# A change to a kernel

A Trainium2 kernel in raw Bass. Each change is traced through the code before it is run; then its result is given, and at the end why.

## The inputs

From the reference program:

~~~python
kernel_name = 'mk_decoder_preln_d1_seqx_r8_05e152'
~~~

The reference program's inputs, by name, type and shape:

~~~text
x: float32 [32, 128, 128]
ctx_1024: float32 [32, 128, 128]
L0_attn_w_qkv: float32 [384, 128]
L0_attn_w_out: float32 [128, 128]
L0_xattn_Wq: float32 [128, 128]
L0_xattn_bq: float32 [128]
L0_xattn_Wk: float32 [128, 128]
L0_xattn_bk: float32 [128]
L0_xattn_Wv: float32 [128, 128]
L0_xattn_bv: float32 [128]
L0_xattn_Wo: float32 [128, 128]
L0_xattn_bo: float32 [128]
L0_ffn_gate_w: float32 [128, 8]
L0_ffn_w1: float32 [8, 128, 512]
L0_ffn_w2: float32 [8, 512, 128]
~~~

## The kernel

This version passes the check below. Parts that the changes do not touch are left out, as marked.

~~~python
import math
import numpy as np
import concourse.bass as bass
from concourse import mybir
P = 128
B = 32
HEADS, HD = 16, 8
BLK = 32
NBLK = P // BLK
G = 4
NG = HEADS // G
WIN = 2 * BLK
PAIRS = HEADS // 2
VC = 2 * HD + 2
SELF_WINDOW, CROSS_WINDOW = 32, 16
SCALE = 1.0 / math.sqrt(HD)
EPS = 1e-5
MASKED = -1e30
E, F, TOPK = 8, 512, 2
FC = F // P
TOKENS = B * P
CAP = TOKENS + P
ROW = P + 4
SLOTS = (TOKENS * TOPK + E * (P - 1)) // P
U = 8
BLOCKS = -(-SLOTS // U) * U
C_IDENT = 0
C_COS = C_IDENT + P
C_SIN = C_COS + 2 * P
C_MASKS = C_SIN + 2 * P
C_HEAD = C_MASKS + 2 * WIN
C_GROUP = C_HEAD + G
C_BEFORE = C_GROUP + NG
C_IOTA = C_BEFORE + P
C_ROWNO = C_IOTA + E
C_REGION = C_ROWNO + 1
C_BLOCKNO = C_REGION + E
C_END = C_BLOCKNO + BLOCKS
KEYS_OF = [(0, None), (0, 1), (2, 1), (2, 3)]
BLOCK_ORDER = (0, 2, 1, 3)
# ... lines 41 to 53 left out
        for slot in range(2):
# ... lines 55 to 73 left out
def build(nc, x_in, ctxT_in, consts_in, wself_in, wcross_in, cols_in, rows_in, gate_in, w1_in, w2_in, out, parts=3):
    from contextlib import ExitStack
    F32, BF16, I32, U32 = mybir.dt.float32, mybir.dt.bfloat16, mybir.dt.int32, mybir.dt.uint32
    ALU, ACT, AX = mybir.AluOpType, mybir.ActivationFunctionType, mybir.AxisListType
    ctx = ExitStack()
    with ctx:
        def sb(name, shape, dt=F32):
            return ctx.enter_context(nc.sbuf_tensor(name, shape, dt))
        def pb(name):
            return ctx.enter_context(nc.psum_tensor(name, [P, 512], F32))
        def sem(name):
            return ctx.enter_context(nc.semaphore(name))
        sent = nc.dram_tensor("sent_rows", [(E + 1) * CAP, ROW], F32, kind="Internal").ap()
        results = nc.dram_tensor("expert_results", [TOPK * TOKENS, P], F32, kind="Internal").ap()
        x = sb("x", [P, B * P])
        consts = sb("consts", [P, C_END])
        wself = sb("wself", [P, 6 * P])
        wcross = sb("wcross", [P, 4 * P])
        cols = sb("cols", [P, 2])
        rows = sb("rows", [P, 2 * P])
        gate = sb("gate", [P, E])
        w1 = sb("w1", [P, E * F])
        w2 = sb("w2", [P, E * F])
        ident_bf = sb("ident_bf", [P, P], BF16)
        minus_ident_bf = sb("minus_ident_bf", [P, P], BF16)
        masks_bf = sb("masks_bf", [P, 2 * WIN], BF16)
        ones_bf = sb("ones_bf", [P, P], BF16)
        before_bf = sb("before_bf", [P, P], BF16)
# ... lines 102 to 110 left out
        turned_cos = sb("turned_cos", [P, 2, P])
        turned_sin = sb("turned_sin", [P, 2, P])
        qk = sb("qk", [P, 2, P])
        q_groups = sb("q_groups", [P, NG, P])
        k_heads = sb("k_heads", [P, G, P + BLK])
        shift = sb("shift", [P, HEADS], BF16)
        probs = sb("probs", [P, HEADS * WIN])
        probsT = sb("probsT", [P, PAIRS, P])
        values = sb("values", [P, 4, NBLK, PAIRS, VC])
        inv_sum = sb("inv_sum", [P, PAIRS, 2])
        att = sb("att", [P, P])
        attT = sb("attT", [P, P])
        p_scores = [pb("p_scores0"), pb("p_scores1")]
        p_probsT = [pb("p_probsT0"), pb("p_probsT1")]
        p_qk, p_v, p_att, p_misc = pb("p_qk"), pb("p_v"), pb("p_att"), pb("p_misc")
# ... lines 126 to 140 left out
        slot_u = sb("slot_u", [P, 4, TOPK], U32)
        result_no = sb("result_no", [P, 2, TOPK])
        pad_row = sb("pad_row", [P, ROW])
        pad_f = sb("pad_f", [P, E + 1])
        pad_u = sb("pad_u", [P, E + 1], U32)
        count_i = sb("count_i", [P, E], I32)
        nblocks_i = sb("nblocks_i", [P, E], I32)
        nblocks = sb("nblocks", [P, E])
# ... lines 149 to 161 left out
        result_at = sb("result_at", [P, U], U32)
        p_gotT, p_hidden, p_y = [p_misc[:, 0:P], p_qk[:, 0:P]], p_scores, [p_att[:, 0:P], p_v[:, 0:P]]
        CH = 4
        back = sb("back", [P, 2, TOPK, CH, P])
        s_x = [sem(f"x_loaded{i}") for i in range(2)]
        s_w = sem("weights_loaded")
        s_moe_w = sem("expert_weights_loaded")
        s_const = sem("constants_made")
        s_zero = sem("buffers_cleared")
# ... lines 171 to 174 left out
        s_qkraw, s_rot, s_qk = sem("qk_in_psum"), sem("rotary_parts"), sem("qk_made")
        s_spread = sem("qk_spread")
        s_scores, s_max, s_shifted = sem("scores_made"), sem("max_made"), sem("scores_shifted")
        s_probs, s_pTraw, s_pT = sem("probs_made"), sem("probsT_in_psum"), sem("probsT_made")
# ... lines 179 to 186 left out
        s_pads, s_padsent, s_table, s_tab = sem("pads_made"), sem("pads_sent"), sem("table_steps"), sem("table_made")
        s_got = [sem(f"rows_got{i}") for i in range(U)]
        s_back = [sem(f"results_sent{i}") for i in range(U)]
        s_gTraw, s_gT, s_up, s_gelu = sem("gotT_in_psum"), sem("gotT_made"), sem("hidden_in_psum"), sem("hidden_made")
        s_w1_now, s_w2_now, s_down, s_y = sem("w1_copied"), sem("w2_copied"), sem("y_in_psum"), sem("y_weighted")
        s_read = [sem(f"results_read{i}") for i in range(2)]
        s_plain = sem("waits_standing_alone")
        s_sum, s_out = sem("results_added"), sem("out_written")
        block = ctx.enter_context(nc.Block())
        def cv(at, n):
            return consts[:, at:at + n]
        def x_of(n):
            return x[:, bass.ts(n, P)]
        ident = cv(C_IDENT, P)
        def key_step(j):
            first, second = KEYS_OF[j]
            at = BLOCK_ORDER.index(first)
            return at, (NBLK if second is None else BLOCK_ORDER.index(second)) - at
        def pair_of_blocks(tile, j):
            at, step = key_step(j)
            n = tile.ndim if hasattr(tile, "ndim") else 2
            if n == 2:
                v = tile.rearrange("p (b k) -> p b k", k=BLK)
                return v[:, at:at + step + 1:step, :]
            v = tile.rearrange("p h (b k) -> p h b k", k=BLK)
            return v[:, :, at:at + step + 1:step, :]
        FIRST = -5
        TURN = 4
        SPAN = [(2, B), (8, B + 5)]
        def steps(eng, kind, step):
            loop_from, last = SPAN[kind]
            turns = (B - 5 - loop_from) // TURN
            for c in range(FIRST, loop_from):
                step(0, c)
            with eng.Fori(0, turns) as h:
                for c in range(loop_from, loop_from + TURN):
                    step(h, c)
            for c in range(loop_from + TURN * turns, last + 1):
                step(0, c)
        def runs(h, c, lead):
            return not isinstance(h, int) or 0 <= c + lead < B
        def wait(eng, s, value):
            if not isinstance(value, int) or value > 0:
                eng.wait_ge(s, value)
        def plain(eng):
            eng.sem_inc(s_plain, 1)
        @block.sync
        def _(sp):
            xv = x_in.rearrange("b s d -> s b d")
            xs = x[:, :].rearrange("p (b d) -> p b d", d=P)
            sp.dma_start(consts[:, :], consts_in).then_inc(s_w, 16)
            sp.dma_start(xs[:, 0:4, :], xv[:, 0:4, :]).then_inc(s_x[0], 16)
            sp.dma_start(wself[:, :], wself_in).then_inc(s_w, 16)
            sp.dma_start(wcross[:, :], wcross_in).then_inc(s_w, 16)
            sp.dma_start(cols[:, :], cols_in).then_inc(s_w, 16)
            sp.dma_start(rows[:, :], rows_in.partition_broadcast(P)).then_inc(s_w, 16)
            sp.dma_start(gate[:, :], gate_in).then_inc(s_w, 16)
            for b in (4, 11, 18, 25):
                sp.dma_start(xs[:, b:b + 7, :], xv[:, b:b + 7, :]).then_inc(s_x[1], 16)
            sp.dma_start(w1[:, :], w1_in).then_inc(s_moe_w, 16)
            sp.dma_start(w2[:, :], w2_in).then_inc(s_moe_w, 16)
            for slot in range(2):
                sp.dma_start(ctxT[:, slot, :], ctxT_in[slot]).then_inc(s_ctx[slot], 16)
            if parts > 1:
              with sp.Fori(1, B // 2) as h:
                for slot in range(2):
                    sp.wait_ge(s_vraw, 2 * h + (B + slot - 1))
                    sp.dma_start(ctxT[:, slot, :], ctxT_in[bass.ds(2 * h + slot, 1)].rearrange("o p t -> (o p) t")).then_inc(s_ctx[slot], 16)
            if parts > 2:
                for slot in range(U):
                    sp.wait_ge(s_back[slot], 16 * BLOCKS // U)
                rv = results.rearrange("(n s) d -> s n d", s=P)
                ov = out.rearrange("b s d -> s b d")
                def read(t):
                    if t >= 2:
                        sp.wait_ge(s_sum, TOPK * (t - 1))
                    for k in range(TOPK):
                        sp.dma_start(back[:, t % 2, k, :, :], rv[:, k * B + t * CH:k * B + (t + 1) * CH, :]).then_inc(s_read[t % 2], 16)
                read(0)
                for t in range(B // CH):
                    if t + 1 < B // CH:
                        read(t + 1)
                    sp.wait_ge(s_sum, TOPK * (t + 1))
                    sp.dma_start(ov[:, t * CH:(t + 1) * CH, :], xs[:, t * CH:(t + 1) * CH, :]).then_inc(s_out, 16)
                sp.wait_ge(s_out, 16 * (B // CH))
            if parts < 3:
                sp.wait_ge(s_res, B * parts)
                sp.dma_start(out.rearrange("b s d -> s b d"), x[:, :].rearrange("p (b d) -> p b d", d=P)).then_inc(s_w, 16)
                sp.wait_ge(s_w, 16 * 7)
        def attention(kind):
            base = B * kind
            own = kind == 0
# ... lines 279 to 282 left out
            def pe_step(h, c):
                def at(lead):
                    return TURN * h + (c + lead)
                def count(lead):
                    return TURN * h + (c + lead + base)
                if runs(h, c, 1):
                    n = count(1)
                    for half in range(2):
                        wait(nc.tensor, s_probs, 2 * n - 1 + half)
                        nc.tensor.matmul(p_scores[half][:, :], ident_bf[:, :],
                                         masks_bf[:, kind * WIN:(kind + 1) * WIN].unsqueeze(1).to_broadcast([P, HEADS // 2, WIN]),
                                         start=True, stop=False, skip_group_check=True)
# ... lines 295 to 344 left out
                if runs(h, c, 2):
                    n = count(2)
                    wait(nc.tensor, s_v, n)
                    src = xnT[:, (c + 2) % 2, :] if own else ctxT[:, (c + 2) % 2, :]
                    for t, j in enumerate((1, 2, 3)):
                        at0, step = key_step(j)
                        for quarter in range(4):
                            pos = at0 + step * (quarter % 2)
                            mm = nc.tensor.matmul(p_v[quarter * BLK:(quarter + 1) * BLK, t * P:(t + 1) * P],
                                                  src[:, pos * BLK:(pos + 1) * BLK], wv, start=True, stop=True)
                    mm.then_inc(s_vraw, 1)
                if runs(h, c, 1):
                    n = count(1)
                    for half in range(2):
                        nc.tensor.wait_ge(s_max, 2 * n + 1 + half)
                        mm = nc.tensor.matmul(p_scores[half][:, :], minus_ident_bf[:, :],
                                              shift[:, half * 8:half * 8 + 8].unsqueeze(2).to_broadcast([P, 8, WIN]),
# ... lines 362 to 391 left out
            def act_step(h, c):
                def count(lead):
                    return TURN * h + (c + lead + base)
# ... lines 395 to 412 left out
                if runs(h, c, 1):
                    n = count(1)
                    for half in range(2):
                        nc.scalar.wait_ge(s_shifted, 2 * n + 1 + half)
                        wait(nc.scalar, s_pTraw, 2 * n - 1 + half)
                        nc.scalar.activation(probs[:, half * 512:half * 512 + 512], p_scores[half][:, :], ACT.Exp, scale=SCALE).then_inc(s_probs, 1)
                if runs(h, c, 3):
                    n = count(3)
                    nc.scalar.wait_ge(s_xTraw, n + 1)
# ... lines 422 to 429 left out
                def count(lead):
                    return TURN * h + (c + lead + base)
# ... lines 432 to 456 left out
            def dve_step(h, c):
                def at(lead):
                    return TURN * h + (c + lead)
                def count(lead):
                    return TURN * h + (c + lead + base)
                norm_now, norm3_now = runs(h, c, 4), not own and runs(h, c, -2)
                if runs(h, c, 1):
                    n = count(1)
                    for half in range(2):
                        nc.vector.wait_ge(s_scores, 2 * n + 1 + half)
                        wait(nc.vector, s_shifted, 2 * n - 1 + half)
                        nc.vector.tensor_reduce(shift[:, half * 8:half * 8 + 8],
                                                    p_scores[half][:, :].rearrange("p (h k) -> p h k", k=WIN), AX.X, ALU.max).then_inc(s_max, 1)
                if runs(h, c, -1):
                    n = count(-1)
                    nc.vector.wait_ge(s_proj, n + 1)
                    if not own:
                        nc.vector.wait_ge(s_bo, n - base + 1)
                    nc.vector.tensor_tensor(x_of(at(-1)), x_of(at(-1)), p_proj, ALU.add).then_inc(s_res, 1)
                if own and runs(h, c, 2):
                    n = count(2)
                    nc.vector.wait_ge(s_qkraw, n + 1)
                    wait(nc.vector, s_spread, n)
                    if True:
                        pq = p_qk[:, :].rearrange("p (t f k) -> p t f k", t=2, f=2)
                        nc.vector.tensor_tensor(turned_cos[:, :, :], pq[:, 0], cv(C_COS, 2 * P).rearrange("p (f k) -> p f k", f=2), ALU.mult)
                        nc.vector.tensor_tensor(turned_sin[:, :, :], pq[:, 1], cv(C_SIN, 2 * P).rearrange("p (f k) -> p f k", f=2), ALU.mult).then_inc(s_rot, 1)
                        nc.vector.wait_ge(s_rot, n + 1)
                        nc.vector.tensor_tensor(qk[:, :, :], turned_cos[:, :, :], turned_sin[:, :, :], ALU.add).then_inc(s_qk, 1)
                if norm_now or norm3_now:
                    n = count(4)
                    nc.vector.wait_ge(s_rstd, n + 1)
# ... lines 489 to 499 left out
                if runs(h, c, 2):
# ... lines 501 to 504 left out
                    if n_is_first(n):
                        nc.vector.wait_ge(s_zero, 3)
                    for t in range(2):
                        lo = t * WIN
                        for j0, j1, n_rows in ((1, NBLK, WIN), (0, 1, BLK)):
                            src_j = 0 if j0 == 0 else j0 - 1
                            src = p_v[lo:lo + n_rows, src_j * P:(src_j + j1 - j0) * P].rearrange(
                                "p (j m t d) -> p j m t d", m=PAIRS, t=2, d=HD)[:, :, :, t, :]
                            dst = values[lo:lo + n_rows, slot, j0:j1, :, t * HD:(t + 1) * HD]
                            if own:
                                a = nc.vector.tensor_copy(dst, src)
                            else:
                                bv = rows[lo:lo + n_rows, 0:P].rearrange("p (m t d) -> p m t d", t=2, d=HD)[:, :, t, :]
                                a = nc.vector.tensor_tensor(dst, src, bv.unsqueeze(1).to_broadcast([n_rows, j1 - j0, PAIRS, HD]), ALU.add)
                    a.then_inc(s_v, 1)
                if runs(h, c, 0):
                    n = count(0)
# ... lines 522 to 529 left out
                if runs(h, c, 5) or (not own and runs(h, c, -1)):
                    n = count(5)
                    wait(nc.vector, s_rstd, n)
                    if runs(h, c, 5):
                        plain(nc.vector)
                        nc.vector.bn_stats(stats[:, 0, :], x_of(at(5))).then_inc(s_stats, 1)
                    if not own and runs(h, c, -1):
                        nc.vector.wait_ge(s_res, count(-1) + 1)
# ... lines 538 to 548 left out
                if not own:
                    route_dve(h, c)
            return pe_step, act_step, pool_step, dve_step
        def n_is_first(n):
            return isinstance(n, int) and n == 0
        CHOOSE_STEPS, PLACE_STEPS = 6, 8
        def choosing(h, c):
            if c % 2 == 0 and runs(h, c, -4):
                return True, TURN // 2 * h + (c - 4) // 2
            return False, None
        def placing(h, c):
            if c % 2 == 1 and runs(h, c, -5):
                return True, TURN // 2 * h + (c - 5) // 2
            return False, None
# ... lines 563 to 582 left out
        def route_bank(eng, h, c):
            now, pair = choosing(h, c)
            if now:
                eng.wait_ge(s_choose, CHOOSE_STEPS * pair + 1)
            now, pair = placing(h, c)
            if now:
                eng.wait_ge(s_begun, pair + 1)
        def route_act(h, c):
            if runs(h, c, -2):
                n = TURN * h + (c - 2)
                nc.scalar.wait_ge(s_x3Traw, n + 1)
                wait(nc.scalar, s_gate, n)
                nc.scalar.copy(x3T[:, :], p_x3T).then_inc(s_x3T, 1)
        def fill_rows(h, c):
            if runs(h, c, -4):
                n = TURN * h + (c - 4)
                t = c % 4
                if not isinstance(h, int) or c - 4 >= 4:
                    nc.scalar.wait_ge(s_sent[t], 32 * h + 32 * ((c - 4) // 4))
                nc.scalar.wait_ge(s_xn3, n + 1)
                nc.scalar.copy(row[:, t, :, 0:P], xn3[:, t:t + 1, :].to_broadcast([P, TOPK, P])).then_inc(s_rows, 1)
        def ratio_act(h, c):
            now, pair = choosing(h, c)
            if now:
                nc.scalar.wait_ge(s_choose, CHOOSE_STEPS * pair + 3)
                wait(nc.scalar, s_place, PLACE_STEPS * pair - PLACE_STEPS + 4)
                for t in range(2):
                    a = nc.scalar.activation(ratio[:, t, :], top[:, t, 0:1], ACT.Exp, bias=top[:, t, 1:2], scale=-1.0)
                a.then_inc(s_ratio, 1)
        def route_pool(h, c):
            if runs(h, c, -6):
                t = (c - 6) % 4
                nc.gpsimd.wait_ge(s_slot, TURN // 2 * h + (c - 6) // 2 + 1)
                nc.gpsimd.wait_ge(s_rows, TURN * h + (c - 6) + 1)
                plain(nc.gpsimd)
                for k in range(TOPK):
                    nc.gpsimd.indirect_dma_start(out=sent, out_offset=bass.IndirectOffsetOnAxis(ap=slot_u[:, t, k:k + 1], axis=0),
                                                 in_=row[:, t, k, :], in_offset=None).then_inc(s_sent[t], 16)
        def route_dve_bank(h, c):
            V = nc.vector
# ... lines 623 to 634 left out
        def route_dve(h, c):
            V = nc.vector
            now, pair = choosing(h, c)
            if now:
                def done(op):
                    op.then_inc(s_choose, 1)
                def needs(j):
                    V.wait_ge(s_choose, CHOOSE_STEPS * pair + j)
                needs(1)
                wait(V, s_ratio, pair)
                plain(V)
                done(V.max(top[:, 0, :], logits[:, 0, :]))
                done(V.max(top[:, 1, :], logits[:, 1, :]))
                needs(3)
                plain(V)
                done(V.max_index(top_at[:, 0, :], top[:, 0, :], logits[:, 0, :]))
                done(V.max_index(top_at[:, 1, :], top[:, 1, :], logits[:, 1, :]))
                needs(5)
                done(V.tensor_copy(top_atf[:, :, :], top_at[:, :, 0:TOPK]))
                needs(6)
                wait(V, s_placed, pair)
                V.tensor_tensor(onehot[:, 0:2 * TOPK, :], cv(C_IOTA, E).unsqueeze(1).to_broadcast([P, 2 * TOPK, E]),
                                top_atf[:, :, :].rearrange("p t k -> p (t k)").unsqueeze(2).to_broadcast([P, 2 * TOPK, E]),
                                ALU.is_equal).then_inc(s_onehot, 1)
            now, pair = placing(h, c)
            if now:
                def done(op):
                    op.then_inc(s_place, 1)
                def needs(j):
                    V.wait_ge(s_place, PLACE_STEPS * pair + j)
                V.wait_ge(s_ratio, pair + 1)
                done(V.tensor_scalar(ratio1[:, :, :], ratio[:, :, :], 1.0, None, ALU.add))
                half = slice((c - 5) % 4, (c - 5) % 4 + 2)
                if not isinstance(h, int) or c - 5 >= 4:
                    for t in range(half.start, half.stop):
                        V.wait_ge(s_sent[t], 32 * h + 32 * ((c - 5) // 4))
                needs(2)
                done(V.reciprocal(row[:, half, 0, P:P + 1], ratio1[:, :, :]))
                needs(3)
                done(V.tensor_tensor(row[:, half, 1, P:P + 1], row[:, half, 0, P:P + 1], ratio[:, :, :], ALU.mult))
                needs(1)
                V.wait_ge(s_onehot, pair + 1)
                done(V.tensor_tensor(mine[:, :, :], place[:, :, :], onehot[:, 0:2 * TOPK, :], ALU.mult))
                done(V.tensor_copy(row[:, half, :, P + 1:P + 2].squeeze(3), result_no[:, :, :]))
                needs(5)
                done(V.tensor_reduce(slot_f[:, :], mine[:, :, :], AX.X, ALU.add))
                needs(6)
                done(V.tensor_scalar(result_no[:, :, :], result_no[:, :, :], float(2 * P), None, ALU.add))
                needs(8)
                V.tensor_copy(slot_u[:, half, :].rearrange("p t k -> p (t k)"), slot_f[:, :]).then_inc(s_slot, 1)
        def route_table():
            V = nc.vector
            count = [0]
            def chain(op):
                op.then_inc(s_table, 1)
                count[0] += 1
                V.wait_ge(s_table, count[0])
            taken = begin[:, :]
            V.wait_ge(s_begun, B // 2)
            chain(V.tensor_scalar(pad_f[:, 0:E], taken, consts[:, C_ROWNO:C_ROWNO + 1], None, ALU.add))
            chain(V.tensor_scalar(pad_f[:, E:E + 1], consts[:, C_ROWNO:C_ROWNO + 1], float(E * CAP), None, ALU.add))
            V.tensor_copy(pad_u[:, :], pad_f[:, :]).then_inc(s_pads, 1)
            chain(V.tensor_tensor(nblocks[:, :], taken, cv(C_REGION, E), ALU.subtract))
            chain(V.tensor_scalar(count_i[:, :], nblocks[:, :], float(P - 1), None, ALU.add))
            chain(V.tensor_scalar(nblocks_i[:, :], count_i[:, :], 7, None, ALU.arith_shift_right))
            chain(V.tensor_copy(ends[:, 0, :], nblocks_i[:, :]))
            for s_, step in enumerate((1, 2, 4)):
                V.tensor_copy(ends[:, s_ + 1, 0:step], ends[:, s_, 0:step])
                chain(V.tensor_tensor(ends[:, s_ + 1, step:E], ends[:, s_, step:E], ends[:, s_, 0:E - step], ALU.add))
            chain(V.tensor_scalar(skip[:, :], ends[:, 0, :], -float(P), float(CAP), ALU.mult, ALU.add))
            number = cv(C_BLOCKNO, BLOCKS)
            chain(V.tensor_tensor(past[:, :, :], number.unsqueeze(2).to_broadcast([P, BLOCKS, E]),
                                  ends[:, 3:4, :].to_broadcast([P, BLOCKS, E]), ALU.is_ge))
            chain(V.tensor_reduce(block_f[:, 0, :], past[:, :, :], AX.X, ALU.add))
            chain(V.tensor_scalar(block_f[:, 0, :], block_f[:, 0, :], float(E - 1), float(F), ALU.min, ALU.mult))
            chain(V.tensor_tensor(past[:, :, :], past[:, :, :], skip[:, :].unsqueeze(1).to_broadcast([P, BLOCKS, E]), ALU.mult))
            chain(V.tensor_reduce(block_f[:, 1, :], past[:, :, :], AX.X, ALU.add))
            chain(V.scalar_tensor_tensor(out=block_f[:, 1, :], in0=number, scalar=float(P), in1=block_f[:, 1, :], op0=ALU.mult, op1=ALU.add))
            chain(V.tensor_scalar(block_f[:, 1, :], block_f[:, 1, :], float(E * CAP), None, ALU.min))
            V.tensor_copy(block_tab[:, :, :], block_f[:, :, :]).then_inc(s_tab, 1)
        LEAD = 6
        def expert_steps(eng, step):
            loop_from = U + 1
            turns = (BLOCKS - LEAD - loop_from) // U
            cols = {}
            for c in range(-2, loop_from):
                step(0, c, cols)
            with eng.Fori(0, turns) as h:
                cols = {}
                for c in range(loop_from, loop_from + U):
                    step(h, c, cols)
            cols = {}
            for c in range(loop_from + U * turns, BLOCKS + 1):
                step(0, c, cols)
        def block_there(h, c, lead):
            return not isinstance(h, int) or 0 <= c + lead < BLOCKS
        def table_at(which, i):
            return block_tab[0:1, which, bass.ds(i, 1)]
# ... lines 733 to 756 left out
        def read_rows(h, c, lead, n):
            slot = (c + lead) % U
            if not isinstance(h, int) or c + lead >= U:
                nc.scalar.wait_ge(s_y, n + lead + 1 - U)
            first = nc.scalar.value_load(table_at(1, n + lead), min_val=0, max_val=E * CAP)
            nc.scalar.dma_start(got[:, slot, :], sent[bass.ds(first, P), :]).then_inc(s_got[slot], 16)
# ... lines 763 to 779 left out
            def col(lead):
                if c + lead not in cols:
                    cols[c + lead] = nc.vector.value_load(table_at(0, n + lead), min_val=0, max_val=(E - 1) * F)
                return cols[c + lead]
# ... lines 784 to 808 left out
        kinds = [attention(0), attention(1)]
        @block.tensor
        def _(pe):
            pe.wait_ge(s_w, 16 * 6)
            pe.wait_ge(s_const, 6)
            pe.wait_ge(s_zero, 4)
            for k in range(min(parts, 2)):
                steps(pe, k, kinds[k][0])
            if parts > 2:
                pe.wait_ge(s_slot, B // 2)
                expert_steps(pe, expert_pe)
        @block.scalar
        def _(act):
            for k in range(min(parts, 2)):
                steps(act, k, kinds[k][1])
            if parts > 2:
                act.wait_ge(s_tab, 1)
                for slot in range(4):
                    act.wait_ge(s_sent[slot], 16 * TOPK * B // 4)
                act.wait_ge(s_padsent, 16 * (E + 1))
                expert_steps(act, expert_act)
        @block.gpsimd
        def _(pool):
            nc.gpsimd.memset(k_heads[:, :, :], 0.0).then_inc(s_zero, 1)
            pool.wait_ge(s_w, 16 * 6)
            pool.wait_ge(s_const, 8)
            pool.wait_ge(s_zero, 4)
            for k in range(min(parts, 2)):
                steps(pool, k, kinds[k][2])
            if parts > 2:
                pool.wait_ge(s_pads, 2)
                for e in range(E + 1):
                    nc.gpsimd.indirect_dma_start(out=sent, out_offset=bass.IndirectOffsetOnAxis(ap=pad_u[:, e:e + 1], axis=0),
                                                 in_=pad_row[:, :], in_offset=None).then_inc(s_padsent, 16)
                expert_steps(pool, expert_pool)
        @block.vector
        def _(dve):
            dve.wait_ge(s_w, 16 * 6)
            nc.vector.tensor_copy(ident_bf[:, :], ident).then_inc(s_const, 1)
            nc.vector.tensor_scalar(minus_ident_bf[:, :], ident, -1.0, None, ALU.mult).then_inc(s_const, 1)
            nc.vector.tensor_copy(masks_bf[:, :], cv(C_MASKS, 2 * WIN)).then_inc(s_const, 1)
            nc.vector.memset(eps[:, :], EPS).then_inc(s_const, 1)
            nc.vector.memset(minus_half[:, :], -0.5).then_inc(s_const, 1)
            nc.vector.memset(ones_bf[:, :], 1.0).then_inc(s_const, 1)
            nc.vector.tensor_copy(before_bf[:, :], cv(C_BEFORE, P)).then_inc(s_const, 1)
            nc.vector.memset(onehot[:, 2 * TOPK:, :], 0.0).then_inc(s_const, 1)
            nc.vector.memset(values[:, :, :, :, :], 0.0).then_inc(s_zero, 1)
            dve.wait_ge(s_zero, 2)
            every = values[:, :, :, :, :].rearrange("p s j m v -> p (s j m) v")
            nc.vector.memset(every[0:WIN, :, 2 * HD:2 * HD + 1], 1.0).then_inc(s_zero, 1)
            nc.vector.memset(every[WIN:P, :, 2 * HD + 1:VC], 1.0).then_inc(s_zero, 1)
            nc.vector.memset(mean_var[:, :, :], 1.0)
            nc.vector.memset(row[:, :, :, P + 2:ROW], 0.0)
            nc.vector.memset(pad_row[:, :], 0.0).then_inc(s_pads, 1)
            nc.vector.tensor_copy(begin[:, :], cv(C_REGION, E)).then_inc(s_const, 1)
            rowno = consts[:, C_ROWNO:C_ROWNO + 1]
            for t in range(2):
                for k in range(TOPK):
                    nc.vector.tensor_scalar(result_no[:, t, k:k + 1], rowno, float(k * TOKENS + t * P), None, ALU.add).then_inc(s_const, 1)
            dve.wait_ge(s_pads, 1)
            nc.vector.tensor_scalar(pad_row[:, P + 1:P + 2], rowno, float(TOPK * TOKENS), None, ALU.add).then_inc(s_const, 1)
            dve.wait_ge(s_const, 14)
            dve.wait_ge(s_x[0], 16)
            dve.wait_ge(s_x[1], 64)
            for k in range(min(parts, 2)):
                steps(dve, k, kinds[k][3])
            if parts > 2:
                route_table()
                dve.wait_ge(s_moe_w, 32)
                dve.wait_ge(s_tab, 1)
                expert_steps(dve, expert_dve)
                for t in range(B // CH):
                    dve.wait_ge(s_read[t % 2], 32 * (t // 2 + 1))
                    for k in range(TOPK):
                        part = x[:, t * CH * P:(t + 1) * CH * P].rearrange("p (b d) -> p b d", d=P)
                        if k:
                            dve.wait_ge(s_sum, TOPK * t + k)
                        nc.vector.tensor_tensor(part, part, back[:, t % 2, k, :, :], ALU.add).then_inc(s_sum, 1)
def laid_out(i):
    f = lambda a: np.asarray(a)
    qkv, wo = f(i["L0_attn_w_qkv"]), f(i["L0_attn_w_out"])
    half = np.arange(P).reshape(HEADS, 2, HD // 2)[:, ::-1].reshape(-1)
    q, k, v = qkv[0:P], qkv[P:2 * P], qkv[2 * P:]
    order = np.concatenate([np.arange(b * BLK, (b + 1) * BLK) for b in BLOCK_ORDER])
    c = np.ascontiguousarray
    return {
        "x_in": c(f(i["x"])),
        "ctxT_in": c(f(i["ctx_1024"])[:, order].transpose(0, 2, 1)),
        "consts_in": shape_constants(),
        "wself_in": c(np.concatenate([q.T, q[half].T, k.T, k[half].T, v.T, wo.T], axis=1)),
        "wcross_in": c(np.concatenate([f(i["L0_xattn_W" + s]).T for s in "qkvo"], axis=1)),
        "cols_in": c(np.stack([f(i["L0_xattn_bq"]), f(i["L0_xattn_bk"])], axis=1)),
        "rows_in": c(np.concatenate([f(i["L0_xattn_bv"]), f(i["L0_xattn_bo"])])),
        "gate_in": c(f(i["L0_ffn_gate_w"])),
        "w1_in": c(f(i["L0_ffn_w1"]).transpose(1, 0, 2).reshape(P, E * F)),
        "w2_in": c(f(i["L0_ffn_w2"]).reshape(E, FC, P, P).transpose(2, 0, 1, 3).reshape(P, E * F)),
    }
def kernel(**inputs):
    import concourse.bacc as _bacc
    from concourse.bass_utils import run_bass_kernel_spmd as _run
    nc = _bacc.Bacc("TRN2", target_bir_lowering=False, num_devices=1)
    arrays = laid_out(inputs)
    args = [nc.dram_tensor(n, a.shape, mybir.dt.from_np(a.dtype), kind="ExternalInput").ap() for n, a in arrays.items()]
    out = nc.dram_tensor("out", (B, P, P), mybir.dt.float32, kind="ExternalOutput").ap()
    build(nc, *args, out)
    r = _run(nc, [arrays], core_ids=[0])
    return r.results[0]["out"]
~~~

## The check

Each version is built for the chip and then run in the instruction-level simulator with its race detector on. The run must end, and the outputs must be finite and agree with the reference within bounds. A version can fail by a data race, a semaphore race, a deadlock, NaN or inf, wrong values, a read of memory that it has not written, or a refusal by the build. The simulator fills memory that was never written with NaN and refuses most reads of bytes that still belong to an earlier tile. The race detector takes semaphore waits and drains, with what follows from them, as order. Queue order serves between TensorE's matmuls and transposes, except in the row-tile case below; on another engine it does not order a compute instruction's write after an earlier compute instruction's read, whatever the distance. It also counts as data races, when nothing orders them, two engines on one PSUM bank and 32-partition quadrant, reads included; two matmuls from different row tiles of one tiling mode into one bank and quadrant; and two Pool instructions in which different Q7 cores both read or both write the same 16 partitions, the cores being counted from each operand's start partition. A wait on an engine's compute instruction covers its earlier compute instructions. Most reads of SBUF or PSUM bytes last written under another tensor's name are refused, padding included.

## Change 1, to the kernel above

~~~diff
--- before.py
+++ after.py
@@ -114,6 +114,8 @@
         q_groups = sb("q_groups", [P, NG, P])
         k_heads = sb("k_heads", [P, G, P + BLK])
         shift = sb("shift", [P, HEADS], BF16)
+        peak = sb("peak", [P, HEADS])
+        lowered = sb("lowered", [P, HEADS, WIN])
         probs = sb("probs", [P, HEADS * WIN])
         probsT = sb("probsT", [P, PAIRS, P])
         values = sb("values", [P, 4, NBLK, PAIRS, VC])
@@ -141,8 +143,7 @@
         slot_u = sb("slot_u", [P, 4, TOPK], U32)
         result_no = sb("result_no", [P, 2, TOPK])
         pad_row = sb("pad_row", [P, ROW])
-        pad_f = sb("pad_f", [P, E + 1])
-        pad_u = sb("pad_u", [P, E + 1], U32)
+        region_end = sb("region_end", [P, E], I32)
         count_i = sb("count_i", [P, E], I32)
         nblocks_i = sb("nblocks_i", [P, E], I32)
         nblocks = sb("nblocks", [P, E])
@@ -162,9 +163,9 @@
         result_at = sb("result_at", [P, U], U32)
         p_gotT, p_hidden, p_y = [p_misc[:, 0:P], p_qk[:, 0:P]], p_scores, [p_att[:, 0:P], p_v[:, 0:P]]
         CH = 4
-        back = sb("back", [P, 2, TOPK, CH, P])
+        back = sb("back", [P, B // CH, TOPK, CH, P])
         s_x = [sem(f"x_loaded{i}") for i in range(2)]
-        s_w = sem("weights_loaded")
+        s_consts, s_wself, s_w = sem("constants_loaded"), sem("self_weights_loaded"), sem("weights_loaded")
         s_moe_w = sem("expert_weights_loaded")
         s_const = sem("constants_made")
         s_zero = sem("buffers_cleared")
@@ -189,7 +190,7 @@
         s_back = [sem(f"results_sent{i}") for i in range(U)]
         s_gTraw, s_gT, s_up, s_gelu = sem("gotT_in_psum"), sem("gotT_made"), sem("hidden_in_psum"), sem("hidden_made")
         s_w1_now, s_w2_now, s_down, s_y = sem("w1_copied"), sem("w2_copied"), sem("y_in_psum"), sem("y_weighted")
-        s_read = [sem(f"results_read{i}") for i in range(2)]
+        s_read = [sem(f"results_read{i}") for i in range(B // CH)]
         s_plain = sem("waits_standing_alone")
         s_sum, s_out = sem("results_added"), sem("out_written")
         block = ctx.enter_context(nc.Block())
@@ -230,49 +231,47 @@
                 eng.wait_ge(s, value)
         def plain(eng):
             eng.sem_inc(s_plain, 1)
+        def send_pads(eng, experts):
+            eng.wait_ge(s_pads, 3)
+            for e in experts:
+                first = eng.value_load(region_end[0:1, e:e + 1], min_val=e * CAP, max_val=(e + 1) * CAP - P)
+                eng.dma_start(sent[bass.ds(first, P), :], pad_row[:, :]).then_inc(s_padsent, 16)
         @block.sync
         def _(sp):
             xv = x_in.rearrange("b s d -> s b d")
             xs = x[:, :].rearrange("p (b d) -> p b d", d=P)
-            sp.dma_start(consts[:, :], consts_in).then_inc(s_w, 16)
             sp.dma_start(xs[:, 0:4, :], xv[:, 0:4, :]).then_inc(s_x[0], 16)
-            sp.dma_start(wself[:, :], wself_in).then_inc(s_w, 16)
-            sp.dma_start(wcross[:, :], wcross_in).then_inc(s_w, 16)
-            sp.dma_start(cols[:, :], cols_in).then_inc(s_w, 16)
-            sp.dma_start(rows[:, :], rows_in.partition_broadcast(P)).then_inc(s_w, 16)
-            sp.dma_start(gate[:, :], gate_in).then_inc(s_w, 16)
+            sp.dma_start(wself[:, :], wself_in).then_inc(s_wself, 16)
             for b in (4, 11, 18, 25):
                 sp.dma_start(xs[:, b:b + 7, :], xv[:, b:b + 7, :]).then_inc(s_x[1], 16)
             sp.dma_start(w1[:, :], w1_in).then_inc(s_moe_w, 16)
             sp.dma_start(w2[:, :], w2_in).then_inc(s_moe_w, 16)
             for slot in range(2):
                 sp.dma_start(ctxT[:, slot, :], ctxT_in[slot]).then_inc(s_ctx[slot], 16)
+            sp.wait_ge(s_pads, 2)
+            sp.dma_start(sent[E * CAP:E * CAP + P, :], pad_row[:, :]).then_inc(s_padsent, 16)
             if parts > 1:
               with sp.Fori(1, B // 2) as h:
                 for slot in range(2):
                     sp.wait_ge(s_vraw, 2 * h + (B + slot - 1))
                     sp.dma_start(ctxT[:, slot, :], ctxT_in[bass.ds(2 * h + slot, 1)].rearrange("o p t -> (o p) t")).then_inc(s_ctx[slot], 16)
             if parts > 2:
+                send_pads(sp, range(E // 2))
                 for slot in range(U):
                     sp.wait_ge(s_back[slot], 16 * BLOCKS // U)
                 rv = results.rearrange("(n s) d -> s n d", s=P)
                 ov = out.rearrange("b s d -> s b d")
-                def read(t):
-                    if t >= 2:
-                        sp.wait_ge(s_sum, TOPK * (t - 1))
+                for t in range(B // CH):
                     for k in range(TOPK):
-                        sp.dma_start(back[:, t % 2, k, :, :], rv[:, k * B + t * CH:k * B + (t + 1) * CH, :]).then_inc(s_read[t % 2], 16)
-                read(0)
+                        sp.dma_start(back[:, t, k, :, :], rv[:, k * B + t * CH:k * B + (t + 1) * CH, :]).then_inc(s_read[t], 16)
                 for t in range(B // CH):
-                    if t + 1 < B // CH:
-                        read(t + 1)
                     sp.wait_ge(s_sum, TOPK * (t + 1))
                     sp.dma_start(ov[:, t * CH:(t + 1) * CH, :], xs[:, t * CH:(t + 1) * CH, :]).then_inc(s_out, 16)
                 sp.wait_ge(s_out, 16 * (B // CH))
             if parts < 3:
                 sp.wait_ge(s_res, B * parts)
                 sp.dma_start(out.rearrange("b s d -> s b d"), x[:, :].rearrange("p (b d) -> p b d", d=P)).then_inc(s_w, 16)
-                sp.wait_ge(s_w, 16 * 7)
+                sp.wait_ge(s_w, 16 * 5)
         def attention(kind):
             base = B * kind
             own = kind == 0
@@ -288,7 +287,7 @@
                 if runs(h, c, 1):
                     n = count(1)
                     for half in range(2):
-                        wait(nc.tensor, s_probs, 2 * n - 1 + half)
+                        wait(nc.tensor, s_shifted if n_of_self(n) else s_probs, 2 * n - 1 + half)
                         nc.tensor.matmul(p_scores[half][:, :], ident_bf[:, :],
                                          masks_bf[:, kind * WIN:(kind + 1) * WIN].unsqueeze(1).to_broadcast([P, HEADS // 2, WIN]),
                                          start=True, stop=False, skip_group_check=True)
@@ -346,14 +345,13 @@
                     n = count(2)
                     wait(nc.tensor, s_v, n)
                     src = xnT[:, (c + 2) % 2, :] if own else ctxT[:, (c + 2) % 2, :]
-                    for t, j in enumerate((1, 2, 3)):
-                        at0, step = key_step(j)
+                    for v in range(2):
                         for quarter in range(4):
-                            pos = at0 + step * (quarter % 2)
-                            mm = nc.tensor.matmul(p_v[quarter * BLK:(quarter + 1) * BLK, t * P:(t + 1) * P],
+                            pos = BLOCK_ORDER.index(2 * v + quarter % 2)
+                            mm = nc.tensor.matmul(p_v[quarter * BLK:(quarter + 1) * BLK, v * P:(v + 1) * P],
                                                   src[:, pos * BLK:(pos + 1) * BLK], wv, start=True, stop=True)
                     mm.then_inc(s_vraw, 1)
-                if runs(h, c, 1):
+                if not own and runs(h, c, 1):
                     n = count(1)
                     for half in range(2):
                         nc.tensor.wait_ge(s_max, 2 * n + 1 + half)
@@ -415,7 +413,9 @@
                     for half in range(2):
                         nc.scalar.wait_ge(s_shifted, 2 * n + 1 + half)
                         wait(nc.scalar, s_pTraw, 2 * n - 1 + half)
-                        nc.scalar.activation(probs[:, half * 512:half * 512 + 512], p_scores[half][:, :], ACT.Exp, scale=SCALE).then_inc(s_probs, 1)
+                        nc.scalar.activation(probs[:, half * 512:half * 512 + 512],
+                                             lowered[:, half * 8:half * 8 + 8, :].rearrange("p h k -> p (h k)") if own else p_scores[half][:, :],
+                                             ACT.Exp, scale=SCALE).then_inc(s_probs, 1)
                 if runs(h, c, 3):
                     n = count(3)
                     nc.scalar.wait_ge(s_xTraw, n + 1)
@@ -459,30 +459,40 @@
                     return TURN * h + (c + lead)
                 def count(lead):
                     return TURN * h + (c + lead + base)
+                def turn_qk(h, c):
+                    if not runs(h, c, 2):
+                        return
+                    n = count(2)
+                    nc.vector.wait_ge(s_qkraw, n + 1)
+                    wait(nc.vector, s_spread, n)
+                    pq = p_qk[:, :].rearrange("p (t f k) -> p t f k", t=2, f=2)
+                    nc.vector.tensor_tensor(turned_cos[:, :, :], pq[:, 0], cv(C_COS, 2 * P).rearrange("p (f k) -> p f k", f=2), ALU.mult)
+                    nc.vector.tensor_tensor(turned_sin[:, :, :], pq[:, 1], cv(C_SIN, 2 * P).rearrange("p (f k) -> p f k", f=2), ALU.mult).then_inc(s_rot, 1)
+                    nc.vector.wait_ge(s_rot, n + 1)
+                    nc.vector.tensor_tensor(qk[:, :, :], turned_cos[:, :, :], turned_sin[:, :, :], ALU.add).then_inc(s_qk, 1)
                 norm_now, norm3_now = runs(h, c, 4), not own and runs(h, c, -2)
+                if own and not runs(h, c, 1):
+                    turn_qk(h, c)
                 if runs(h, c, 1):
                     n = count(1)
                     for half in range(2):
+                        if own and half == 1:
+                            turn_qk(h, c)
                         nc.vector.wait_ge(s_scores, 2 * n + 1 + half)
                         wait(nc.vector, s_shifted, 2 * n - 1 + half)
-                        nc.vector.tensor_reduce(shift[:, half * 8:half * 8 + 8],
+                        nc.vector.tensor_reduce((peak if own else shift)[:, half * 8:half * 8 + 8],
                                                     p_scores[half][:, :].rearrange("p (h k) -> p h k", k=WIN), AX.X, ALU.max).then_inc(s_max, 1)
+                        if own:
+                            nc.vector.wait_ge(s_max, 2 * n + 1 + half)
+                            wait(nc.vector, s_probs, 2 * n - 1 + half)
+                            nc.vector.tensor_tensor(lowered[:, half * 8:half * 8 + 8, :], p_scores[half][:, :].rearrange("p (h k) -> p h k", k=WIN),
+                                                    peak[:, half * 8:half * 8 + 8].unsqueeze(2).to_broadcast([P, 8, WIN]), ALU.subtract).then_inc(s_shifted, 1)
                 if runs(h, c, -1):
                     n = count(-1)
                     nc.vector.wait_ge(s_proj, n + 1)
                     if not own:
                         nc.vector.wait_ge(s_bo, n - base + 1)
                     nc.vector.tensor_tensor(x_of(at(-1)), x_of(at(-1)), p_proj, ALU.add).then_inc(s_res, 1)
-                if own and runs(h, c, 2):
-                    n = count(2)
-                    nc.vector.wait_ge(s_qkraw, n + 1)
-                    wait(nc.vector, s_spread, n)
-                    if True:
-                        pq = p_qk[:, :].rearrange("p (t f k) -> p t f k", t=2, f=2)
-                        nc.vector.tensor_tensor(turned_cos[:, :, :], pq[:, 0], cv(C_COS, 2 * P).rearrange("p (f k) -> p f k", f=2), ALU.mult)
-                        nc.vector.tensor_tensor(turned_sin[:, :, :], pq[:, 1], cv(C_SIN, 2 * P).rearrange("p (f k) -> p f k", f=2), ALU.mult).then_inc(s_rot, 1)
-                        nc.vector.wait_ge(s_rot, n + 1)
-                        nc.vector.tensor_tensor(qk[:, :, :], turned_cos[:, :, :], turned_sin[:, :, :], ALU.add).then_inc(s_qk, 1)
                 if norm_now or norm3_now:
                     n = count(4)
                     nc.vector.wait_ge(s_rstd, n + 1)
@@ -505,17 +515,18 @@
                     if n_is_first(n):
                         nc.vector.wait_ge(s_zero, 3)
                     for t in range(2):
-                        lo = t * WIN
-                        for j0, j1, n_rows in ((1, NBLK, WIN), (0, 1, BLK)):
-                            src_j = 0 if j0 == 0 else j0 - 1
-                            src = p_v[lo:lo + n_rows, src_j * P:(src_j + j1 - j0) * P].rearrange(
-                                "p (j m t d) -> p j m t d", m=PAIRS, t=2, d=HD)[:, :, :, t, :]
-                            dst = values[lo:lo + n_rows, slot, j0:j1, :, t * HD:(t + 1) * HD]
-                            if own:
-                                a = nc.vector.tensor_copy(dst, src)
-                            else:
-                                bv = rows[lo:lo + n_rows, 0:P].rearrange("p (m t d) -> p m t d", t=2, d=HD)[:, :, t, :]
-                                a = nc.vector.tensor_tensor(dst, src, bv.unsqueeze(1).to_broadcast([n_rows, j1 - j0, PAIRS, HD]), ALU.add)
+                        for key_slot in range(2):
+                            lo = t * WIN + key_slot * BLK
+                            for v in range(2):
+                                js = [j for j in range(NBLK) if KEYS_OF[j][key_slot] == 2 * v + key_slot]
+                                src = p_v[lo:lo + BLK, v * P:(v + 1) * P].rearrange("p (m t d) -> p m t d", t=2, d=HD)[:, :, t, :]
+                                src = src.unsqueeze(1).to_broadcast([BLK, len(js), PAIRS, HD])
+                                dst = values[lo:lo + BLK, slot, js[0]:js[-1] + 1, :, t * HD:(t + 1) * HD]
+                                if own:
+                                    a = nc.vector.tensor_copy(dst, src)
+                                else:
+                                    bv = rows[lo:lo + BLK, 0:P].rearrange("p (m t d) -> p m t d", t=2, d=HD)[:, :, t, :]
+                                    a = nc.vector.tensor_tensor(dst, src, bv.unsqueeze(1).to_broadcast([BLK, len(js), PAIRS, HD]), ALU.add)
                     a.then_inc(s_v, 1)
                 if runs(h, c, 0):
                     n = count(0)
@@ -531,6 +542,8 @@
                     n = count(5)
                     wait(nc.vector, s_rstd, n)
                     if runs(h, c, 5):
+                        if own and isinstance(h, int) and c == -1:
+                            nc.vector.wait_ge(s_x[1], 64)
                         plain(nc.vector)
                         nc.vector.bn_stats(stats[:, 0, :], x_of(at(5))).then_inc(s_stats, 1)
                     if not own and runs(h, c, -1):
@@ -549,6 +562,8 @@
                 if not own:
                     route_dve(h, c)
             return pe_step, act_step, pool_step, dve_step
+        def n_of_self(n):
+            return (n.max_val if not isinstance(n, int) else n) <= B
         def n_is_first(n):
             return isinstance(n, int) and n == 0
         CHOOSE_STEPS, PLACE_STEPS = 6, 8
@@ -691,9 +706,7 @@
                 V.wait_ge(s_table, count[0])
             taken = begin[:, :]
             V.wait_ge(s_begun, B // 2)
-            chain(V.tensor_scalar(pad_f[:, 0:E], taken, consts[:, C_ROWNO:C_ROWNO + 1], None, ALU.add))
-            chain(V.tensor_scalar(pad_f[:, E:E + 1], consts[:, C_ROWNO:C_ROWNO + 1], float(E * CAP), None, ALU.add))
-            V.tensor_copy(pad_u[:, :], pad_f[:, :]).then_inc(s_pads, 1)
+            V.tensor_copy(region_end[:, :], taken).then_inc(s_pads, 1)
             chain(V.tensor_tensor(nblocks[:, :], taken, cv(C_REGION, E), ALU.subtract))
             chain(V.tensor_scalar(count_i[:, :], nblocks[:, :], float(P - 1), None, ALU.add))
             chain(V.tensor_scalar(nblocks_i[:, :], count_i[:, :], 7, None, ALU.arith_shift_right))
@@ -809,19 +822,30 @@
         kinds = [attention(0), attention(1)]
         @block.tensor
         def _(pe):
-            pe.wait_ge(s_w, 16 * 6)
+            pe.wait_ge(s_consts, 16)
+            pe.wait_ge(s_wself, 16)
             pe.wait_ge(s_const, 6)
             pe.wait_ge(s_zero, 4)
             for k in range(min(parts, 2)):
+                if k == 1:
+                    pe.wait_ge(s_w, 16 * 4)
                 steps(pe, k, kinds[k][0])
             if parts > 2:
                 pe.wait_ge(s_slot, B // 2)
                 expert_steps(pe, expert_pe)
         @block.scalar
         def _(act):
+            act.dma_start(consts[:, :], consts_in).then_inc(s_consts, 16)
+            act.dma_start(wcross[:, :], wcross_in).then_inc(s_w, 16)
+            act.dma_start(cols[:, :], cols_in).then_inc(s_w, 16)
+            act.dma_start(rows[:, :], rows_in.partition_broadcast(P)).then_inc(s_w, 16)
+            act.dma_start(gate[:, :], gate_in).then_inc(s_w, 16)
             for k in range(min(parts, 2)):
+                if k == 1:
+                    act.wait_ge(s_w, 16 * 4)
                 steps(act, k, kinds[k][1])
             if parts > 2:
+                send_pads(act, range(E // 2, E))
                 act.wait_ge(s_tab, 1)
                 for slot in range(4):
                     act.wait_ge(s_sent[slot], 16 * TOPK * B // 4)
@@ -830,27 +854,20 @@
         @block.gpsimd
         def _(pool):
             nc.gpsimd.memset(k_heads[:, :, :], 0.0).then_inc(s_zero, 1)
-            pool.wait_ge(s_w, 16 * 6)
+            pool.wait_ge(s_consts, 16)
             pool.wait_ge(s_const, 8)
             pool.wait_ge(s_zero, 4)
             for k in range(min(parts, 2)):
+                if k == 1:
+                    pool.wait_ge(s_w, 16 * 4)
                 steps(pool, k, kinds[k][2])
             if parts > 2:
-                pool.wait_ge(s_pads, 2)
-                for e in range(E + 1):
-                    nc.gpsimd.indirect_dma_start(out=sent, out_offset=bass.IndirectOffsetOnAxis(ap=pad_u[:, e:e + 1], axis=0),
-                                                 in_=pad_row[:, :], in_offset=None).then_inc(s_padsent, 16)
                 expert_steps(pool, expert_pool)
         @block.vector
         def _(dve):
-            dve.wait_ge(s_w, 16 * 6)
-            nc.vector.tensor_copy(ident_bf[:, :], ident).then_inc(s_const, 1)
-            nc.vector.tensor_scalar(minus_ident_bf[:, :], ident, -1.0, None, ALU.mult).then_inc(s_const, 1)
-            nc.vector.tensor_copy(masks_bf[:, :], cv(C_MASKS, 2 * WIN)).then_inc(s_const, 1)
             nc.vector.memset(eps[:, :], EPS).then_inc(s_const, 1)
             nc.vector.memset(minus_half[:, :], -0.5).then_inc(s_const, 1)
             nc.vector.memset(ones_bf[:, :], 1.0).then_inc(s_const, 1)
-            nc.vector.tensor_copy(before_bf[:, :], cv(C_BEFORE, P)).then_inc(s_const, 1)
             nc.vector.memset(onehot[:, 2 * TOPK:, :], 0.0).then_inc(s_const, 1)
             nc.vector.memset(values[:, :, :, :, :], 0.0).then_inc(s_zero, 1)
             dve.wait_ge(s_zero, 2)
@@ -860,17 +877,23 @@
             nc.vector.memset(mean_var[:, :, :], 1.0)
             nc.vector.memset(row[:, :, :, P + 2:ROW], 0.0)
             nc.vector.memset(pad_row[:, :], 0.0).then_inc(s_pads, 1)
+            dve.wait_ge(s_consts, 16)
+            nc.vector.tensor_copy(ident_bf[:, :], ident).then_inc(s_const, 1)
+            nc.vector.tensor_scalar(minus_ident_bf[:, :], ident, -1.0, None, ALU.mult).then_inc(s_const, 1)
+            nc.vector.tensor_copy(masks_bf[:, :], cv(C_MASKS, 2 * WIN)).then_inc(s_const, 1)
+            nc.vector.tensor_copy(before_bf[:, :], cv(C_BEFORE, P)).then_inc(s_const, 1)
             nc.vector.tensor_copy(begin[:, :], cv(C_REGION, E)).then_inc(s_const, 1)
             rowno = consts[:, C_ROWNO:C_ROWNO + 1]
             for t in range(2):
                 for k in range(TOPK):
                     nc.vector.tensor_scalar(result_no[:, t, k:k + 1], rowno, float(k * TOKENS + t * P), None, ALU.add).then_inc(s_const, 1)
             dve.wait_ge(s_pads, 1)
-            nc.vector.tensor_scalar(pad_row[:, P + 1:P + 2], rowno, float(TOPK * TOKENS), None, ALU.add).then_inc(s_const, 1)
-            dve.wait_ge(s_const, 14)
+            nc.vector.tensor_scalar(pad_row[:, P + 1:P + 2], rowno, float(TOPK * TOKENS), None, ALU.add).then_inc(s_pads, 1)
+            dve.wait_ge(s_const, 13)
             dve.wait_ge(s_x[0], 16)
-            dve.wait_ge(s_x[1], 64)
             for k in range(min(parts, 2)):
+                if k == 1:
+                    dve.wait_ge(s_w, 16 * 4)
                 steps(dve, k, kinds[k][3])
             if parts > 2:
                 route_table()
@@ -878,12 +901,12 @@
                 dve.wait_ge(s_tab, 1)
                 expert_steps(dve, expert_dve)
                 for t in range(B // CH):
-                    dve.wait_ge(s_read[t % 2], 32 * (t // 2 + 1))
+                    dve.wait_ge(s_read[t], 16 * TOPK)
                     for k in range(TOPK):
                         part = x[:, t * CH * P:(t + 1) * CH * P].rearrange("p (b d) -> p b d", d=P)
                         if k:
                             dve.wait_ge(s_sum, TOPK * t + k)
-                        nc.vector.tensor_tensor(part, part, back[:, t % 2, k, :, :], ALU.add).then_inc(s_sum, 1)
+                        nc.vector.tensor_tensor(part, part, back[:, t, k, :, :], ALU.add).then_inc(s_sum, 1)
 def laid_out(i):
     f = lambda a: np.asarray(a)
     qkv, wo = f(i["L0_attn_w_qkv"]), f(i["L0_attn_w_out"])
~~~

### Trace

1. Hunks in order.
   - New SBUF `peak`, `lowered`; `pad_f`/`pad_u` become `region_end`; `back` grows to 8 slots, `s_read` to 8 semaphores; `s_w` splits into `s_consts`, `s_wself`, `s_w`.
   - `send_pads` on SP and ACT replaces the Pool scatters; SP drops the `s_sum` wait before reads.
   - PE mask matmul waits on `s_shifted` in self; `p_v` holds two column groups, not three; the self shift matmul goes.
   - ACT Exp reads `lowered` in self. DVE: `turn_qk` moves between the halves, a subtract is added, the `values` copies are recut, the `s_x[1]` wait moves.
   - `n_of_self` is added; `s_const` is reordered and its total becomes 13; `s_w` waits sit before kind 1.

2. Space and names. `lowered` adds 4096 B, `peak` 64 B, `back` 24576 B per partition. The large tensors (x 16384, w1 and w2 16384 each, values 9216, `back` 32768, consts 3972) come nowhere near 208 KiB. Eight more semaphores are added. `region_end`, `peak` and `lowered` are each written by DVE under that name before their readers' waits.

3. Self scores. Is `p_scores[half]` free when the mask matmul overwrites it? DVE reduces into `peak`, waits `s_max >= 2n+1+half`, subtracts from `p_scores`, and increments `s_shifted`. ACT now reads only `lowered`. For n=5, half 0, PE waits for `s_shifted` 9, which is the subtract of n=4 half 0 (2*4+1). For n=0 the values -1 and 0 are skipped, and the bank is fresh. The subtract has one PSUM input and one SBUF input, so the one-PSUM-input limit in the Trainium skill's page "PSUM — Partial Sum Buffer" holds. The same-engine read of `peak` has its own semaphore wait.

4. `lowered` reuse: the write waits `s_probs 2n-1+half`, the Exp of n-1 on that half. `peak` reuse: the reduce waits `s_shifted 2n-1+half`, the subtract that last read it. ACT waits `s_shifted 2n+1+half`. All three orders are explicit. For n=31, half 1, these are `s_probs` 62, `s_max` 64, `s_shifted` 64.

5. Does `s_shifted`, now incremented by DVE and then PE, race? At cross c=-1, n=32, `n_of_self(32)` is true, so PE waits 63 and 64. DVE has therefore finished all 64 before PE can issue increment 65. Waits up to 64 are met by DVE only, later ones by PE only. For n=33 PE waits `s_probs` 65, the cross Exp of n=32 half 0. In loops, self n has maximum 4*5+6=26, while cross n starts at 41, so `max_val <= B` separates them. That the index expression offers `max_val` is builder behaviour not printed here.

6. Numerics: masked scores near -1e30 minus a finite peak stay finite and negative, and Exp gives 0; the row maximum gives 1. Before, the shift was the bf16 maximum; either shift cancels in the normalisation.

7. `turn_qk` placement. Could it wait on PE work that needs half 1's subtract? The removed self shift matmul stood behind the V matmuls in the PE step. The qk matmul of c+2 lies in left-out lines ahead of it or in an earlier step. `s_spread >= n` (spread of c+1) is already implied by the scores of c+1 half 0, just waited for. At c=-2 `runs(1)` is false and the separate call handles tile 0; at c=30 and 31 `runs(2)` is false. The reuse waits on `turned_*` and `qk` travel with it. The only work that moved behind it is half 1 and the residual add; nothing printed makes tile c+2's qk need either of them.

8. Values. PE quarter q writes block `2*v + q%2` at rows 32q, columns 128v. DVE at key slot 0 has v=0 → j 0,1; v=1 → j 2,3. At key slot 1, v=0 → j 1,2; v=1 → j 3. These match `KEYS_OF`, every js is contiguous, and j=0 slot 1 keeps its memset zeros. The starts 0, 32, 64, 96 span 32 rows each, and `rows` starts on the same partition. The final `a.then_inc(s_v, 1)` covers all eight copies.

9. `s_const` order: eps, minus_half, ones, onehot =4; ident 5, minus_ident 6, masks 7, before 8, begin 9, result_no 10 to 13. PE still waits for only 6, while `masks_bf` is number 7. Is its first read, PE c=-1, unordered? DVE waits `s_const` 13 before any step, so `s_stats` for tile 0 follows all constants. ACT's wait on `s_xTraw` shows that PE transposes tile 0 at a step around c=-3, and the scores path needs that normalised tile first. PE's exact wait is in left-out lines, but the normalised input cannot exist before `s_stats`. The mask read thus comes after number 13 through that chain. `before_bf` is read in routing, later still. Pool's wait of 8 covers eps, minus_half and onehot.

10. Loads. PE waits consts and wself; DVE and Pool wait consts; ACT's first compute follows DVE stats. wcross, cols, rows and gate are four DMAs, 64, awaited by every compute engine before kind 1. `x_of(4)` is first read by `bn_stats` at c=-1, exactly where the `s_x[1] >= 64` wait stands; tiles 0 to 3 have `s_x[0]`.

11. Pads. `s_pads`: memset 1, `pad_row` column 2, `region_end` 3. SP waits 2 for the spare region and `send_pads` waits 3. The count is 1+4+4=9 DMAs, 144, matching `16 * (E + 1)`. The start `begin[e]` lies from e*CAP to e*CAP+4096 = (e+1)*CAP-P, within `max_val`. The rows written begin after the last token row, so they are disjoint from the scatters. ACT's reads follow 144 and all `s_sent`. ACT issues its own pads before that wait, and SP's pads need only DVE, so no cycle forms. Copying float `begin` to I32 is exact for integers below 2^24.

12. Tail: each `back[:, t]` has its own buffer and semaphore, two DMAs give 32 = 16*TOPK, and reads follow every `s_back` wait. Removing the `s_sum` wait is harmless since no slot is reused. The constants' moved memsets (`mean_var`, `row`) are covered by DVE's wait on `s_pads` 1.

13. Weighing: no printed line yields a fault. The riskiest new access is the mask matmul overwriting `p_scores` in self, closed by `wait(nc.tensor, s_shifted if n_of_self(n) else s_probs, 2 * n - 1 + half)`. Next is PE's read of `masks_bf`, closed by `dve.wait_ge(s_const, 13)` ahead of the first stats. Residual doubt lies in `max_val`, the left-out PE order around qk, and the direct pad DMAs beside indirect ones. The forecast is that the version passes.

Verdict before the run: it passes the check (chance of passing: 82 in 100).

### Result

The version passed the check.

## Why change 1 passed

A near version deadlocked:

~~~text
DeadlockException: Deadlock detected!
simulate(): machine quiescent with 9 timeline(s) still parked — deadlock:
  Core 0: PE waits for SP, SP waits for DVE, DVE waits for PE.
  The program has branches, so an instruction said to be still to come may never run.
  Core 0: PE is stuck at I-1469 (Matmult, kernel.py:327): ctx_loaded0 (Sem108) is 16 and must be >= 32. SP I-78 (DMACopy, kernel.py:257) would add 16, but comes 5 instructions after I-63, where SP is stuck.
  Core 0: SP is stuck at I-63 (DMACopy, kernel.py:252): pads_made (Sem154) is 1 and must be >= 2. DVE I-8612 (TensorCopy, kernel.py:709) would add 1, but comes 814 instructions after I-7238, where DVE is stuck.
[cut]
~~~

From that version to this one:

~~~diff
--- before.py
+++ after.py
@@ -889,6 +889,6 @@
                     nc.vector.tensor_scalar(result_no[:, t, k:k + 1], rowno, float(k * TOKENS + t * P), None, ALU.add).then_inc(s_const, 1)
             dve.wait_ge(s_pads, 1)
-            nc.vector.tensor_scalar(pad_row[:, P + 1:P + 2], rowno, float(TOPK * TOKENS), None, ALU.add).then_inc(s_const, 1)
-            dve.wait_ge(s_const, 14)
+            nc.vector.tensor_scalar(pad_row[:, P + 1:P + 2], rowno, float(TOPK * TOKENS), None, ALU.add).then_inc(s_pads, 1)
+            dve.wait_ge(s_const, 13)
             dve.wait_ge(s_x[0], 16)
             for k in range(min(parts, 2)):
~~~

The riskiest place is SP's new wait before the cross-context loop: `sp.wait_ge(s_pads, 2)`. Behind it on the same queue stand the reloads of `ctxT`.

In this version DVE supplies both increments before its first step: `nc.vector.memset(pad_row[:, :], 0.0).then_inc(s_pads, 1)`, then the `pad_row[:, P + 1:P + 2]` write with `.then_inc(s_pads, 1)`. SP passes early, and that write is ordered before the pad DMA. `send_pads` waits for 3, which the `region_end` copy adds. SP meets that wait only after its loop.

In the near version the column write incremented `s_const`. `s_pads` stood at 1, and its next increment, the message's TensorCopy I-8612, lies in `route_table`, after all of DVE's attention steps. PE needed `ctx_loaded0` at 32, the load of context tile 2 by SP I-78; SP was parked at I-63; DVE waited for PE. The message prints that cycle. By the code, only two `s_pads` increments existed there, so the later wait for 3 could not have been met either (not run).

The rule comes from code and message: an engine's queue stops at an unmet wait, so the increment must not depend on work queued behind it. `dve.wait_ge(s_const, 13)` matches the moved increment: 4 + 4 + 1 + 4 = 13.

The trace in hindsight. The forecast was right, but step 11 only partly reached the reason. It counted `s_pads` 1, 2, 3 correctly, yet never placed the wait for 2 ahead of the `ctxT` loop.

Step 11 is false in "SP's pads need only DVE". The third increment follows DVE's cross steps; these need PE, and PE needs SP's context loads. No cycle forms because increment 2 comes before the steps and the waits for 3 come after the loop.

Step 12 is false in "moved memsets (`mean_var`, `row`)": those lines are unchanged, and the constant copies moved behind them.

The other numbers recount correctly, 3972 B, 24576 B and 144 among them. Steps 7, 9 and 10 rested partly on left-out lines. The pass settles `max_val`, the qk order and the pad DMAs for the checker, not for the chip.

To carry over. When a wait is placed on a queue ahead of loads that other engines need, list every increment of its semaphore in order and check that the one meeting it does not depend on those loads.
